# A change to a kernel

A Trainium2 kernel in raw Bass. Each change is traced through the code before it is run; then its result is given, and at the end why.

## The inputs

From the reference program:

~~~python
kernel_name = 'mk_conv_preact_d2_conv_nchw512_r2_324dd7'
~~~

The reference program's inputs, by name, type and shape:

~~~text
x: float32 [4, 256, 32, 32]
L0_conv_h_qkv_w: float32 [256, 384]
L0_conv_h_proj_w: float32 [128, 128]
L0_conv_h_proj_b: float32 [128]
L0_conv_l_q_w: float32 [256, 128]
L0_conv_l_kv_w: float32 [256, 256]
L0_conv_l_proj_w: float32 [128, 128]
L0_conv_l_proj_b: float32 [128]
L1_conv_weight: float32 [256, 256, 3, 3]
L1_conv_bias: float32 [256]
L1_conv_mask_weight: float32 [256]
L1_conv_filter: float32 [256, 1]
~~~

## The kernel

This version passes the check below. Parts that the changes do not touch are left out, as marked.

~~~python
from contextlib import ExitStack
import concourse.bass as bass
from concourse import mybir
F32 = mybir.dt.float32
F32R = mybir.dt.float32r
I32 = mybir.dt.int32
ALU = mybir.AluOpType
ACT = mybir.ActivationFunctionType
AX_X = mybir.AxisListType.X
P = 128
B, C, H, W = 4, 256, 32, 32
KT = C // P
HW = H * W
WS = 2
NW = WS * WS
HG, WG = H // WS, W // WS
G = HG * WG
HALF = 512
HEADS, HD = 4, 32
# ... lines 20 to 23 left out
SM = SC + 2
NB = HW // P
TAPS = 9
PADW = W + 2
# ... lines 28 to 37 left out
SEL_COLS = NW * P
WQ, WK, WV, WLQ, WLK, WLV = (P * i for i in range(6))
WCOLS = 6 * P
LA_SLOT = (0, 1, 2, 0, 1, 2, 0, 1)
ST_SLOT = (0, 1, 0, 1, 1, 2, 0, 1)
# ... lines 43 to 48 stand in the diff
    if not (isinstance(n, int) and n <= 0):
        eng.wait_ge(sem, n)
class Chain:
    def __init__(self, eng, sem, length, image):
        self.eng, self.sem, self.base, self.length, self.n = eng, sem, image * length, length, 0
    def __call__(self, ins):
        self.n += 1
        ins.then_inc(self.sem, 1)
        if self.n < self.length:
            self.eng.wait_ge(self.sem, self.base + self.n)
def build(nc, x, wqkv, whp, wlp, bh, bl, cw, cb, mw, filt, consts, selectors, out):
    with ExitStack() as ctx:
        def sb(name, shape, dt=F32):
            return ctx.enter_context(nc.sbuf_tensor(name, shape, dt))
        def sem(name):
            return ctx.enter_context(nc.semaphore(name))
        xy = sb("xy", [P, B * KT * HW])
        cst = sb("cst", [P, C_ALL])
        sel = sb("sel", [P, NW, P], F32R)
        w_hi = sb("w_hi", [P, KT, WCOLS], F32R)
        w_lo = sb("w_lo", [P, KT, WCOLS], F32R)
        w_out = sb("w_out", [P, 2, P])
        bias = sb("bias", [P, 2])
        cw_hi = sb("cw_hi", [P, KT * TAPS * C], F32R)
        cw_lo = sb("cw_lo", [P, KT * TAPS * C], F32R)
        cbias = sb("cbias", [P, KT])
        mwf = sb("mwf", [P, 3, KT])
# ... lines 76 to 86 stand in the diff
        k_w = sb("k_w", [P, HW])
        v_w = sb("v_w", [P, HW])
        qs = sb("qs", [P, HEADS, HW], F32R)
        ks = sb("ks", [P, HEADS, G], F32R)
# ... lines 91 to 100 stand in the diff
        s_den = sb("s_den", [P, NB, HEADS])
        l_max = sb("l_max", [P, P])
        im_hi = sb("im_hi", [P, KT, PADW * PADW], F32R)
# ... lines 104 to 109 stand in the diff
        rc = sb("rc", [P, KT, 2, H])
        rw = sb("rw", [P, KT, 2, H])
        mu = sb("mu", [P, KT, 2])
        sx = gn[1][:, 2:4]
        cps = ctx.enter_context(nc.psum_tensor("cps", [P, 2, HALF], F32))
        slot = [ctx.enter_context(nc.psum_tensor(f"slot{i}", [P, 2, HALF], F32)) for i in range(3)]
        flat = [s[:].rearrange("p a b -> p (a b)") for s in slot]
        x_in = [sem(f"x_in{b}") for b in range(B)]
        w_in, cw_in, c_in = sem("w_in"), sem("cw_in"), sem("c_in")
        out_done = sem("out_done")
        w_ready = sem("w_ready")
        cw_split = sem("cw_split")
        zeroed = sem("zeroed")
        zeroed_dve = sem("zeroed_dve")
        gn_c = [sem("gn1_c"), sem("gn2_c")]
        gn_pe = [sem("gn1_pe"), sem("gn2_pe")]
        mask_c, soft_c, pool_c = sem("mask_c"), sem("soft_c"), sem("pool_c")
        xhi_ready, xn_ready = sem("xhi_ready"), sem("xn_ready")
        xlo_ready = sem("xlo_ready")
        proj_pe = sem("proj_pe")
        qkv_sb = sem("qkv_sb")
        lq_act, lq_dve = sem("lq_act"), sem("lq_dve")
        lk_act, lk_dve = sem("lk_act"), sem("lk_dve")
        stacked, max_stacked = sem("stacked"), sem("max_stacked")
        prod_ready = sem("prod_ready")
        ssum_pe, ssum_sb = sem("ssum_pe"), sem("ssum_sb")
        stok_pe, sexp = sem("stok_pe"), sem("sexp")
        pt_pe, pt_act = sem("pt_pe"), sem("pt_act")
        la_pe, la_max = sem("la_pe"), sem("la_max")
        lmt_pe, lm_dve = sem("lmt_pe"), sem("lm_dve")
# ... lines 140 to 146 stand in the diff
        msum, masked = sem("msum"), sem("masked")
        im_act, im_dve = sem("im_act"), sem("im_dve")
        conv_pe, conv_out = sem("conv_pe"), sem("conv_out")
# ... lines 150 to 155 stand in the diff
                step(b, False, False)
# ... lines 157 to 176 stand in the diff
                    sp.dma_start(out[bass.ds(b, 1), o].rearrange("b p n -> p (b n)"), img(b, o)).then_inc(out_done, 16)
            def conv_counts(b):
                return [b * GROUPS + 2 * (o + 1) for o in range(KT)]
            def step(b, first, last):
                fixed = first or last
                lo_there, max_there = [n if fixed else sp.snap(n) for n in (b + 1, (b + 1) * 2)]
                if not first:
                    prev = b - 1
                    stored = conv_counts(prev)
                    if not fixed:
                        prev, *stored = [sp.snap(n) for n in (prev, *stored)]
                sp.wait_ge(lk_dve, lo_there)
                for i, (q, k) in enumerate(((lq_hi, lk_hi), (lq_lo, lk_hi), (lq_hi, lk_lo))):
                    to = slice(HD * i, HD * (i + 1))
                    sp.dma_start(ks[to].bitcast(F32), k.bitcast(F32)).then_inc(stacked, 16)
                    sp.dma_start(qs[to].bitcast(F32), q.bitcast(F32)).then_inc(stacked, 16)
# ... lines 193 to 199 stand in the diff
            sp.wait_ge(out_done, B * KT * 16)
        CONST_LOADS = 9 * 16
        STACK, MAX_STACK = 6 * 16, 2 * 16
        @block.gpsimd
        def _(pool):
            def mask_sum(b, pooled):
                pool.wait_ge(mask_c, (b + 1) * N_MASK)
                pool.wait_ge(pool_c, pooled * N_POOL)
                for k in range(KT):
                    nc.gpsimd.tensor_tensor(mask[:, k].rearrange("p (h w) -> p h w", h=H),
                                            rw[:, k, 0].unsqueeze(2).to_broadcast([P, H, W]),
                                            rw[:, k, 1].unsqueeze(1).to_broadcast([P, H, W]),
                                            ALU.add).then_inc(msum, 1)
            def products(b, keys):
                for j in keys:
                    nc.gpsimd.tensor_tensor(
                        qk[:, j].rearrange("p (n w) -> p n w", n=NW),
# ... lines 217 to 248 stand in the diff
                    src = img(b, k).rearrange("p (hg a wg b) -> p a b hg wg", hg=HG, a=WS, wg=WG, b=WS)
                    for t, ready in ((xn_hi, xhi_ready), (xn, xn_ready)):
                        dst = t[:, k].rearrange("p (a b hg wg) -> p a b hg wg", a=WS, b=WS, hg=HG)
                        for a in range(WS):
                            last = nc.scalar.activation(dst[:, a], src[:, a], ACT.Identity,
# ... lines 254 to 269 stand in the diff
                act.wait_ge(pool_c, normalised * N_POOL)
# ... lines 271 to 277 stand in the diff
                    nc.scalar.activation(inner, mask[:, k].rearrange("p (h w) -> p h w", h=H),
                                         ACT.Relu).then_inc(im_act, 1)
            def exp_scores(b, tiles):
                for i in tiles:
                    act.wait_ge(st_pe, b * LT + i + 1)
                    nc.scalar.activation(probs[:, i], flat[ST_SLOT[i]], ACT.Exp, scale=SCALE / NW)\
                        .then_inc(st_exp, 1)
# ... lines 285 to 293 stand in the diff
                act.wait_ge(ssum_pe, b + 1)
                nc.scalar.copy(q_w[:], flat[0]).then_inc(ssum_sb, 1)
                act.wait_ge(soft_c, b * N_SOFT + SOFT_READ)
                nc.scalar.activation(s_exp, s_exp, ACT.Exp, scale=SCALE).then_inc(sexp, 1)
                exp_scores(b, range(LT - NW))
                act.wait_ge(pt_pe, b + 1)
                nc.scalar.copy(p_w, flat[2]).then_inc(pt_act, 1)
                act.wait_ge(pv_dve, b + 1)
# ... lines 302 to 316 stand in the diff
                    for half in range(2):
                        last = nc.vector.bn_stats(s[:, k, half], img(b, k, half * HALF, HALF))
                link(last)
                nc.vector.memset(g[:, 7], 0.0)
                for k in range(KT):
                    last = nc.vector.bn_aggr(m[:, k], s[:, k].rearrange("p a b -> p (a b)"))
# ... lines 323 to 328 stand in the diff
                link(nc.vector.tensor_tensor(g[:, 2], g[:, 0], g[:, 0], ALU.mult))
                link(nc.vector.scalar_tensor_tensor(g[:, 3], g[:, 1], EPS, g[:, 2], ALU.add, ALU.subtract))
                link(nc.vector.tensor_scalar(g[:, 4], g[:, 3], -0.5, None, ALU.mult))
                link(nc.vector.tensor_scalar(g[:, 7].bitcast(I32), g[:, 3].bitcast(I32), 1, None,
                                             ALU.logical_shift_right))
                link(nc.vector.tensor_scalar(g[:, 5].bitcast(I32), g[:, 7].bitcast(I32), -1.0, float(MAGIC),
                                             ALU.mult, ALU.add))
                for _ in range(3):
                    link(nc.vector.tensor_tensor(g[:, 7], g[:, 5], g[:, 5], ALU.mult))
                    link(nc.vector.tensor_tensor(g[:, 7], g[:, 7], g[:, 4], ALU.mult))
                    link(nc.vector.scalar_tensor_tensor(g[:, 5], g[:, 7], 1.5, g[:, 5], ALU.add, ALU.mult))
                link(nc.vector.scalar_tensor_tensor(g[:, 6], g[:, 0], -1.0, g[:, 5], ALU.mult, ALU.mult))
# ... lines 341 to 348 stand in the diff
                    nc.vector.tensor_tensor(xn_lo[:, k], xn[:, k], xn_hi[:, k].bitcast(F32),
                                            ALU.subtract).then_inc(xlo_ready, 1)
                link = Chain(dve, pool_c, N_POOL, b)
                link(nc.vector.tensor_tensor(pool_t, xn[:, :, 0:2 * G], xn[:, :, 2 * G:4 * G], ALU.add))
# ... lines 353 to 364 stand in the diff
                                             cst[:, C_IX:C_IX + H].unsqueeze(1).to_broadcast([P, 2 * KT, H]), ALU.mult))
                link(nc.vector.tensor_reduce(m4, both[1], AX_X, ALU.add))
                link(nc.vector.tensor_tensor(sx[:, 0], mv[1][:, :, 0], g[:, 0], ALU.subtract))
                link(nc.vector.scalar_tensor_tensor(sx[:, 0], sx[:, 0], float(HW), g[:, 5], ALU.mult, ALU.mult))
# ... lines 369 to 384 left out
                assert link.n == N_MASK
            def masked_image(b):
                for k in range(KT):
                    dve.wait_ge(msum, b * KT + k + 1)
# ... lines 389 to 395 stand in the diff
                    nc.vector.scalar_tensor_tensor(inner[1], mask[:, k].rearrange("p (h w) -> p h w", h=H), 0.0,
                                                   inner[0].bitcast(F32), ALU.max, ALU.subtract).then_inc(im_dve, 1)
            def pooled_lo(b):
                dve.wait_ge(lq_act, b + 1)
# ... lines 400 to 411 stand in the diff
                dve.wait_ge(lm_dve, b * 2 + 1)
                nc.vector.tensor_tensor(lm_lo, rows, lm_hi.bitcast(F32), ALU.subtract).then_inc(lm_dve, 1)
            def window_softmax(b):
                link = Chain(dve, soft_c, N_SOFT, b)
# ... lines 416 to 426 left out
            def conv_result(b, groups):
                for g in groups:
                    o, half = divmod(g, 2)
                    dve.wait_ge(conv_pe, b * GROUPS + g + 1)
                    dst = img(b, o, half * HALF, HALF)
                    nc.vector.scalar_tensor_tensor(dst, cps[:, g % 2], cbias[:, o:o + 1], dst, ALU.add,
                                                   ALU.add).then_inc(conv_out, 1)
            def residual(b, k, s):
                dve.wait_ge(out_pe, b * 2 + k + 1)
                y = img(b, k).rearrange("p (hg a wg b) -> p a b hg wg", hg=HG, a=WS, wg=WG, b=WS)
                for n in range(NW):
                    dst = y[:, n // WS, n % WS]
                    last = nc.vector.scalar_tensor_tensor(
# ... lines 440 to 458 stand in the diff
                for j in range(NW):
                    dve.wait_ge(pb_pe, b * NW + j + 1)
                    nc.vector.tensor_tensor(
                        qk[:, j].rearrange("p (n w) -> p n w", n=NW),
                        flat[PB_SLOT[j]].rearrange("p (n w) -> p n w", n=NW),
# ... lines 464 to 510 stand in the diff
            def mm(dst, lhsT, rhs, start, stop):
                return nc.tensor.matmul(dst, lhsT, rhs, start=start, stop=stop)
            def split_mm(dst, lhsT, rhs, start=True, stop=True):
                mm(dst, lhsT[0], rhs[0], start, False)
# ... lines 515 to 518 left out
            class Convolution:
                def __init__(self, b):
                    self.b, self.at = b, 0
                def more(self, n):
                    b = self.b
                    for i in range(self.at, min(self.at + n, GROUPS * CONV_MM)):
                        if i == 0:
                            pe.wait_ge(im_act, (b + 1) * KT)
                            pe.wait_ge(im_dve, (b + 1) * KT)
                        g, m = divmod(i, CONV_MM)
                        if m == 0 and g >= 2:
                            pe.wait_ge(conv_out, b * GROUPS + g - 1)
                        o, half = divmod(g, 2)
                        kt, part = divmod(m, 3)
                        k, tap = divmod(kt, TAPS)
                        dy, dx = divmod(tap, 3)
                        c0 = (k * TAPS + tap) * C + o * P
                        im = (im_hi, im_lo, im_hi)[part][:, k].rearrange("p (h w) -> p h w", h=PADW)
                        y0 = dy + half * (H // 2)
                        ins = mm(cps[:, g % 2].rearrange("p (h w) -> p h w", w=W),
                                 (cw_hi, cw_hi, cw_lo)[part][:, c0:c0 + P],
                                 im[:, y0:y0 + H // 2, dx:dx + W], m == 0, m == CONV_MM - 1)
                        if m == CONV_MM - 1:
# ... lines 542 to 547 stand in the diff
                pe.wait_ge(gn_c[i], b * N_GN + GN_SENT)
                mm(slot[1 + i][:, 0, 0:2 * KT], cst[:, C_GRP:C_GRP + P], mv[i][:].rearrange("p k s -> p (k s)"),
                   True, True).then_inc(gn_pe[i], 1)
            def project(s, c0):
                for i in range(2):
                    for k in range(KT):
                        last = split_mm(slot[s][:, i], (w_hi[:, k, c0:c0 + P], w_lo[:, k, c0:c0 + P]),
                                        (xn_hi[:, k, halves(i)], xn_lo[:, k, halves(i)]), k == 0, k == KT - 1)
                last.then_inc(proj_pe, 1)
            def pooled_scores(b, i):
                h, t = divmod(i, MT)
                for half in range(2):
                    last = mm(slot[ST_SLOT[i]][:, half], ks[0:SM, h, t * P:(t + 1) * P], qs[0:SM, h, halves(half)],
                              True, True)
                last.then_inc(st_pe, 1)
            def by_head(s, lhsT, ready):
                for half in range(2):
                    for t in range(MT):
# ... lines 566 to 592 stand in the diff
                for t in range(MT):
                    m = slice(t * P, (t + 1) * P)
                    for k in range(KT):
# ... lines 596 to 620 stand in the diff
                    for half in range(2):
                        ins = mm(slot[0][HD * j:HD * (j + 1), half], cst[:, C_HEAD:C_HEAD + HD], qk[:, j, halves(half)],
                                 True, True)
                ins.then_inc(ssum_pe, 1)
# ... lines 625 to 632 left out
                pe.wait_ge(max_stacked, (b + 1) * MAX_STACK)
# ... lines 634 to 645 left out
                for j in range(NW):
                    if j < 2:
                        pe.wait_ge(st_exp, b * LT + j + 3)
                    elif j == 3:
                        pe.wait_ge(pv_ready, b * NW + 1)
# ... lines 651 to 654 left out
                pe.wait_ge(pv_ready, b * NW + 2)
                if not last:
                    group_means(b + 1, 0)
                for i in range(LT - NW, LT):
                    if i == 4 and not last:
                        pe.wait_ge(gn_c[0], (b + 1) * N_GN + GN_SENT + 1)
                    elif i in (5, 6):
                        pe.wait_ge(pv_ready, b * NW + i - 2)
# ... lines 663 to 666 left out
                pe.wait_ge(st_exp, (b + 1) * LT)
                by_head(2, lambda t, h: cst[:, C_ONE:C_ONE + HD], lden_pe)
                by_head(0, lambda t, h: lv[:, t, HD * h:HD * (h + 1)], lpv_pe)
                pe.wait_ge(pv_dve, b + 1)
# ... lines 671 to 690 stand in the diff
    c, s = np.zeros((P, C_ALL), np.float32), np.zeros((P, SEL_COLS), np.float32)
    p = np.arange(P)
    c[:, C_ID:C_ID + P] = np.eye(P)
# ... lines 694 to 703 left out
def kernel(x, L0_conv_h_qkv_w, L0_conv_h_proj_w, L0_conv_h_proj_b, L0_conv_l_q_w, L0_conv_l_kv_w, L0_conv_l_proj_w,
# ... lines 705 to 710 left out
    cols = lambda a: np.ascontiguousarray(np.asarray(a).reshape(-1, P).T)
# ... lines 712 to 728 left out
~~~

## The check

Each version is built for the chip and then run in the instruction-level simulator with its race detector on. The run must end, and the outputs must be finite and agree with the reference within bounds. A version can fail by a data race, a semaphore race, a deadlock, NaN or inf, wrong values, a read of memory that it has not written, or a refusal by the build. The simulator fills memory that was never written with NaN and refuses most reads of bytes that still belong to an earlier tile.

## Change 1, to the kernel above

~~~diff
--- before.py
+++ after.py
@@ -43,6 +43,8 @@
 PB_SLOT = (0, 1, 2, 0)
 GROUPS = 2 * KT
 CONV_MM = KT * TAPS * 3
+TAIL_END = 5
+FRONT = (0, 10, 4, 4, 20, 16, 0)
 N_GN, N_MASK, N_SOFT, N_POOL = 20, 17, 7, 4
 GN_SENT, SOFT_READ = 4, 2
 def wait_count(eng, sem, n):
@@ -76,11 +78,7 @@
         xn = sb("xn", [P, KT, HW])
         xn_hi = sb("xn_hi", [P, KT, HW], F32R)
         xn_lo = sb("xn_lo", [P, KT, HW], F32R)
-        hi, lo = (t[:].rearrange("p k n -> p (k n)") for t in (xn_hi, xn_lo))
-        lq_hi, lq_lo = hi[:, 0:HW], lo[:, 0:HW]
-        lk_hi, lk_lo = hi[:, HW:HW + G], lo[:, HW:HW + G]
-        lm_hi, lm_lo = (t[0:NB * HEADS, HW + G:HW + G + P] for t in (hi, lo))
-        p_w = lo[:, 0:HW]
+        p_w = xn_lo[:, 0]
         pool_hi = sb("pool_hi", [P, KT, G], F32R)
         pool_lo = sb("pool_lo", [P, KT, G], F32R)
         q_w = sb("q_w", [P, HW])
@@ -91,10 +89,12 @@
         lv = sb("lv", [P, MT, P])
         probs = sb("probs", [P, LT, HW])
         qk = probs[:, LT - NW:LT, :]
-        raw = probs[:].rearrange("p a b -> p (a b)")
-        raw_cw = raw[:, 0:KT * TAPS * C]
-        raw_sel = raw[:, raw.shape[1] - SEL_COLS:]
-        raw_w = raw[:, KT * TAPS * C:KT * TAPS * C + KT * WCOLS].rearrange("p (k n) -> p k n", k=KT)
+        lq_hi, lq_lo = probs[:, 0].bitcast(F32R), probs[:, 1]
+        lk_hi, lk_lo = probs[:, 2, 0:G].bitcast(F32R), probs[:, 2, G:2 * G]
+        lm_hi, lm_lo = probs[0:NB * HEADS, 3, 0:P].bitcast(F32R), probs[0:NB * HEADS, 3, P:2 * P]
+        raw = qk.rearrange("p a b -> p (a b)")
+        raw_w = raw[:, 0:KT * WCOLS].rearrange("p (k n) -> p k n", k=KT)
+        raw_sel = raw[:, KT * WCOLS:KT * WCOLS + SEL_COLS]
         s_soft = k_w[:].rearrange("p (n j r) -> p n j r", n=NB, j=NW)
         s_exp, s_hi = s_soft[:, :, :, 0:HEADS], s_soft[:, :, :, HEADS:2 * HEADS]
         s_max = sb("s_max", [P, NB, HEADS])
@@ -104,6 +104,9 @@
         im_lo = sb("im_lo", [P, KT, PADW * PADW], F32R)
         mask = sb("mask", [P, KT, HW])
         pool_t, pool_s = mask[:, :, 0:2 * G], mask[:, :, 2 * G:3 * G]
+        first_taps = (TAPS - 1) * C
+        raw_cw = [((0, first_taps), xy[:, (B - KT + k) * KT * HW:][:, 0:first_taps]) for k in range(KT)]
+        raw_cw = [(raw_cw[k], ((first_taps, TAPS * C), mask[:, k, 3 * G:])) for k in range(KT)]
         st = [sb(f"st{i}", [P, KT, 2, 6]) for i in range(2)]
         mv = [sb(f"mv{i}", [P, KT, 2]) for i in range(2)]
         gn = [sb(f"gn{i}", [P, 8, KT]) for i in range(2)]
@@ -140,7 +143,7 @@
         pb_pe, pv_ready = sem("pb_pe"), sem("pv_ready")
         pv_pool, pv_dve = sem("pv_pool"), sem("pv_dve")
         st_pe, st_exp = sem("st_pe"), sem("st_exp")
-        lden_pe, linv_act, linv_dve = sem("lden_pe"), sem("linv_act"), sem("linv_dve")
+        lden_pe, linv = sem("lden_pe"), sem("linv")
         lpv_pe, lnorm = sem("lpv_pe"), sem("lnorm")
         out_pe, y_ready = sem("out_pe"), sem("y_ready")
         yn_ready = sem("yn_ready")
@@ -150,6 +153,11 @@
         block = ctx.enter_context(nc.Block())
         def img(b, k, lo=0, n=HW):
             return xy[:, bass.ds(b * (KT * HW) + (k * HW + lo), n)]
+        def image_before_read(eng, b):
+            if isinstance(b, int) and b == B - 1:
+                eng.wait_ge(conv_pe, b * GROUPS)
+            else:
+                eng.wait_ge(la_pe, (b + 1) * NB + TAIL_END + 1)
         def run(eng, step):
             step(0, True, False)
             with eng.Fori(1, B - 1) as b:
@@ -157,20 +165,22 @@
             step(B - 1, False, True)
         @block.sync
         def _(sp):
-            for b in range(B):
+            def load(b):
                 for k in range(KT):
                     sp.dma_start(img(b, k), x[b, k]).then_inc(x_in[b], 16)
+            for b in range(B - KT):
+                load(b)
                 if b == 0:
                     sp.dma_start(cst[:], consts).then_inc(c_in, 16)
-                    sp.dma_start(raw_sel, selectors).then_inc(c_in, 16)
                     for c0, src in zip((WQ, WLQ, WLK), wqkv):
                         for k in range(KT):
                             sp.dma_start(raw_w[:, k, c0:c0 + src.shape[2]], src[k]).then_inc(w_in, 16)
-                    for dst, src in ((w_out[:, 0], whp), (w_out[:, 1], wlp), (bias[:, 0:1], bh), (bias[:, 1:2], bl),
+                    for dst, src in ((raw_sel, selectors), (w_out[:, 0], whp), (w_out[:, 1], wlp), (bias[:, 0:1], bh), (bias[:, 1:2], bl),
                                      (cbias[:], cb), (mwf[:, 0], mw), (mwf[:, 1], filt)):
                         sp.dma_start(dst, src).then_inc(c_in, 16)
                     for k in range(KT):
-                        sp.dma_start(raw_cw[:, k * TAPS * C:(k + 1) * TAPS * C], cw[k]).then_inc(cw_in, 16)
+                        for (c0, c1), to in raw_cw[k]:
+                            sp.dma_start(to, cw[k][:, c0:c1]).then_inc(cw_in, 16)
             def store(b, counts):
                 for o in range(KT):
                     sp.wait_ge(conv_out, counts[o])
@@ -193,7 +203,11 @@
                 sp.wait_ge(lm_dve, max_there)
                 for i, t in enumerate((lm_hi, lm_lo)):
                     sp.dma_start(qs[SC + i:SC + i + 1].bitcast(F32), t.bitcast(F32)).then_inc(max_stacked, 16)
-                if not first:
+                if first:
+                    for k in range(KT):
+                        sp.wait_ge(cw_split, 2 * KT + 2 * (k + 1))
+                        load(B - KT + k)
+                else:
                     store(prev, stored)
             run(sp, step)
             store(B - 1, conv_counts(B - 1))
@@ -217,32 +231,38 @@
                         q_w[:].rearrange("p (n w) -> p n w", n=NW),
                         k_w[:, j * G:(j + 1) * G].unsqueeze(1).to_broadcast([P, NW, G]),
                         ALU.mult).then_inc(prod_ready, 1)
+            def split_conv_weights():
+                pool.wait_ge(cw_in, 2 * KT * 16)
+                pieces = [(k * TAPS * C, cols, src) for k in range(KT) for cols, src in raw_cw[k]]
+                for base, (c0, c1), src in pieces:
+                    nc.gpsimd.tensor_scalar(cw_hi[:, base + c0:base + c1], src, 1.0, 0.0, ALU.mult,
+                                            ALU.add).then_inc(cw_split, 1)
+                for i, (base, (c0, c1), src) in enumerate(pieces):
+                    pool.wait_ge(cw_split, 2 * KT + i)
+                    nc.gpsimd.tensor_tensor(cw_lo[:, base + c0:base + c1], src, cw_hi[:, base + c0:base + c1].bitcast(F32),
+                                            ALU.subtract).then_inc(cw_split, 1)
             def step(b, first, last):
                 pool.wait_ge(qkv_sb, b * 3 + 2)
                 wait_count(pool, lpv_pe, b)
-                products(b, (0, 1))
-                if not first:
+                products(b, range(NW))
+                if first:
+                    split_conv_weights()
+                else:
                     mask_sum(b - 1, b + 1)
-                products(b, (2, 3))
                 for j in (0, 2):
                     pool.wait_ge(pv_ready, b * NW + j + 2)
                     nc.gpsimd.tensor_tensor(qk[:, j], qk[:, j], qk[:, j + 1], ALU.add).then_inc(pv_pool, 1)
-            for t in (im_hi, im_lo):
+            for k, t in enumerate((im_hi, im_lo)):
+                if k:
+                    pool.wait_ge(zeroed, k)
                 nc.gpsimd.memset(t[:].bitcast(F32), 0.0).then_inc(zeroed, 1)
-            pool.wait_ge(cw_in, KT * 16)
-            nc.gpsimd.tensor_scalar(cw_hi[:], raw_cw, 1.0, 0.0, ALU.mult, ALU.add).then_inc(cw_split, 1)
-            pool.wait_ge(cw_split, 1)
-            nc.gpsimd.tensor_tensor(cw_lo[:], raw_cw, cw_hi[:].bitcast(F32), ALU.subtract).then_inc(cw_split, 1)
-            pool.wait_ge(cw_split, 2)
-            pool.wait_ge(w_ready, 3)
+            pool.wait_ge(w_ready, 5)
             run(pool, step)
             mask_sum(B - 1, B)
         @block.scalar
         def _(act):
             def normalise(b):
                 act.wait_ge(gn_c[0], (b + 1) * N_GN)
-                wait_count(act, stacked, b * STACK)
-                wait_count(act, max_stacked, b * MAX_STACK)
                 wait_count(act, xlo_ready, b * KT)
                 wait_count(act, pool_c, b * N_POOL)
                 for k in range(KT):
@@ -254,16 +274,17 @@
                                                         bias=gn[0][:, 6, k:k + 1], scale=gn[0][:, 5, k:k + 1])
                         last.then_inc(ready, 1)
             def projections(b):
-                wait_count(act, y_ready, b * KT)
-                for i, dst in enumerate((q_w, k_w, v_w)):
-                    act.wait_ge(proj_pe, b * 5 + i + 1)
-                    nc.scalar.copy(dst[:], flat[i]).then_inc(qkv_sb, 1)
-                act.wait_ge(proj_pe, b * 5 + 4)
+                wait_count(act, lpv_pe, b)
+                act.wait_ge(proj_pe, b * 5 + 1)
                 nc.scalar.copy(lq_hi, flat[0]).then_inc(lq_act, 1)
-                act.wait_ge(proj_pe, b * 5 + 5)
+                act.wait_ge(proj_pe, b * 5 + 2)
                 nc.scalar.copy(lk_hi, slot[1][:, 0, 0:G]).then_inc(lk_act, 1)
                 nc.scalar.activation(lv[:].rearrange("p a b -> p (a b)"), slot[1][:, 1, 0:MT * P], ACT.Copy,
                                      scale=1.0 / NW).then_inc(lk_act, 1)
+                wait_count(act, y_ready, b * KT)
+                for i, (s, dst) in enumerate(((2, q_w), (0, k_w), (1, v_w))):
+                    act.wait_ge(proj_pe, b * 5 + i + 3)
+                    nc.scalar.copy(dst[:], flat[s]).then_inc(qkv_sb, 1)
             def conv_input(b, normalised):
                 act.wait_ge(gn_c[1], (b + 1) * N_GN)
                 act.wait_ge(xlo_ready, normalised * KT)
@@ -271,7 +292,7 @@
                 for k in range(KT):
                     nc.scalar.activation(xn[:, k], img(b, k), ACT.Identity, bias=gn[1][:, 6, k:k + 1],
                                          scale=gn[1][:, 5, k:k + 1]).then_inc(yn_ready, 1)
-                wait_count(act, conv_pe, b * GROUPS)
+                image_before_read(act, b)
                 for k in range(KT):
                     act.wait_ge(masked, b * KT + k + 1)
                     inner = im_hi[:, k].rearrange("p (h w) -> p h w", h=PADW)[:, 1:H + 1, 1:W + 1]
@@ -285,9 +306,6 @@
             def step(b, first, last):
                 if first:
                     normalise(b)
-                    act.wait_ge(zeroed, 2)
-                    act.wait_ge(w_ready, 3)
-                    act.wait_ge(cw_split, 2)
                 projections(b)
                 if not first:
                     conv_input(b - 1, b + 1)
@@ -302,15 +320,13 @@
                 exp_scores(b, range(LT - NW, LT))
                 if not last:
                     normalise(b + 1)
-                act.wait_ge(lden_pe, b + 1)
-                nc.scalar.activation(k_w[:], flat[2], ACT.Ln).then_inc(linv_act, 1)
-                act.wait_ge(linv_act, b * 2 + 1)
-                nc.scalar.activation(k_w[:], k_w[:], ACT.Exp, scale=-1.0).then_inc(linv_act, 1)
+                if first:
+                    act.wait_ge(zeroed, 2)
             run(act, step)
             conv_input(B - 1, B)
         @block.vector
         def _(dve):
-            def statistics(b, i):
+            def statistics(b, i, meanwhile=None):
                 link = Chain(dve, gn_c[i], N_GN, b)
                 s, m, g = st[i], mv[i], gn[i]
                 for k in range(KT):
@@ -323,6 +339,8 @@
                 link(last)
                 link(nc.vector.tensor_tensor(g[:, 2], m[:, :, 0], m[:, :, 0], ALU.mult))
                 link(nc.vector.tensor_tensor(m[:, :, 1], m[:, :, 1], g[:, 2], ALU.add))
+                if meanwhile:
+                    meanwhile()
                 dve.wait_ge(gn_pe[i], b + 1)
                 src = slot[1 + i][:, 0, 0:2 * KT].rearrange("p (k s) -> p s k", s=2)
                 link(nc.vector.tensor_copy(g[:, 0:2], src))
@@ -341,8 +359,6 @@
                 assert link.n == N_GN
             def split_input(b):
                 wait_count(dve, proj_pe, b * 5)
-                wait_count(dve, stacked, b * STACK)
-                wait_count(dve, max_stacked, b * MAX_STACK)
                 for k in range(KT):
                     dve.wait_ge(xhi_ready, b * KT + k + 1)
                     dve.wait_ge(xn_ready, b * KT + k + 1)
@@ -353,12 +369,16 @@
                 link(nc.vector.tensor_tensor(pool_s, pool_t[:, :, 0:G], pool_t[:, :, G:2 * G], ALU.add))
                 link(nc.vector.tensor_copy(pool_hi[:], pool_s))
                 link(nc.vector.tensor_tensor(pool_lo[:], pool_s, pool_hi[:].bitcast(F32), ALU.subtract))
+            def line_sums(b):
+                y = xy[:, bass.ds(b * (KT * HW), KT * HW)]
+                nc.vector.tensor_reduce(rc[:, :, 0], y.rearrange("p (k h w) -> p k h w", k=KT, h=H), AX_X, ALU.add)
+                nc.vector.tensor_reduce(rc[:, :, 1], y.rearrange("p (k h w) -> p k w h", k=KT, h=H), AX_X,
+                                        ALU.add).then_inc(mask_c, 1)
             def mask_parts(b):
                 link = Chain(dve, mask_c, N_MASK, b)
+                link.n = 1
+                dve.wait_ge(mask_c, b * N_MASK + 1)
                 g = gn[1]
-                y = xy[:, bass.ds(b * (KT * HW), KT * HW)]
-                nc.vector.tensor_reduce(rc[:, :, 0], y.rearrange("p (k h w) -> p k h w", k=KT, h=H), AX_X, ALU.add)
-                link(nc.vector.tensor_reduce(rc[:, :, 1], y.rearrange("p (k h w) -> p k w h", k=KT, h=H), AX_X, ALU.add))
                 both = [t[:].rearrange("p k s n -> p (k s) n") for t in (rc, rw)]
                 m4 = mu[:].rearrange("p k s -> p (k s)")
                 link(nc.vector.tensor_tensor(both[1], both[0],
@@ -389,7 +409,8 @@
                     dve.wait_ge(yn_ready, b * KT + k + 1)
                     nc.vector.scalar_tensor_tensor(mask[:, k], mask[:, k], -1.0, xn[:, k], ALU.max,
                                                    ALU.mult).then_inc(masked, 1)
-                wait_count(dve, conv_pe, b * GROUPS)
+            def image_lo(b):
+                image_before_read(dve, b)
                 for k in range(KT):
                     dve.wait_ge(im_act, b * KT + k + 1)
                     inner = [t[:, k].rearrange("p (h w) -> p h w", h=PADW)[:, 1:H + 1, 1:W + 1] for t in (im_hi, im_lo)]
@@ -400,12 +421,13 @@
                 nc.vector.tensor_tensor(lq_lo, flat[0], lq_hi.bitcast(F32), ALU.subtract).then_inc(lq_dve, 1)
                 dve.wait_ge(lk_act, b * 2 + 2)
                 nc.vector.tensor_tensor(lk_lo, slot[1][:, 0, 0:G], lk_hi.bitcast(F32), ALU.subtract).then_inc(lk_dve, 1)
-            def maxima(b):
-                for n in range(NB):
+            def maxima(b, blocks):
+                for n in blocks:
                     dve.wait_ge(la_pe, b * NB + n + 1)
                     nc.vector.tensor_reduce(l_max[:, bass.ds(n, HEADS, step=NB)],
                                             flat[LA_SLOT[n]].rearrange("p (h m) -> p h m", h=HEADS), AX_X, ALU.max,
                                             negate=True).then_inc(la_max, 1)
+            def maxima_parts(b):
                 dve.wait_ge(lmt_pe, b + 1)
                 rows = slot[2][0:NB * HEADS, 0, 0:P]
                 nc.vector.tensor_copy(lm_hi, rows).then_inc(lm_dve, 1)
@@ -440,19 +462,25 @@
                         dst, flat[s][:, n * G:(n + 1) * G].rearrange("p (hg wg) -> p hg wg", hg=HG),
                         bias[:, k:k + 1], dst, ALU.add, ALU.add)
                 last.then_inc(y_ready, 1)
+            def masks(b):
+                dve.wait_ge(y_ready, (b + 1) * KT)
+                statistics(b, 1, lambda: line_sums(b))
+            def front(b, first):
+                pooled_lo(b)
+                if not first:
+                    masks(b - 1)
+                maxima(b, range(3))
+                if not first:
+                    mask_parts(b - 1)
+                maxima(b, range(3, 5))
+                if not first:
+                    masked_image(b - 1)
+                maxima(b, range(5, 6))
+                if not first:
+                    image_lo(b - 1)
+                maxima(b, range(6, NB))
+                maxima_parts(b)
             def step(b, first, last):
-                if first:
-                    dve.wait_ge(x_in[0], KT * 16)
-                    statistics(b, 0)
-                    split_input(b)
-                else:
-                    dve.wait_ge(y_ready, b * KT)
-                    statistics(b - 1, 1)
-                    mask_parts(b - 1)
-                pooled_lo(b)
-                if not first:
-                    masked_image(b - 1)
-                maxima(b)
                 window_softmax(b)
                 if not first:
                     conv_result(b - 1, (0,))
@@ -464,47 +492,56 @@
                         v_w[:, j * G:(j + 1) * G].unsqueeze(1).to_broadcast([P, NW, G]),
                         ALU.mult).then_inc(pv_ready, 1)
                 if first:
-                    for i in range(1, B):
-                        dve.wait_ge(x_in[i], KT * 16)
+                    dve.wait_ge(x_in[1], KT * 16)
                 if not last:
                     statistics(b + 1, 0)
                 dve.wait_ge(pv_pool, b * 2 + 2)
                 nc.vector.tensor_tensor(q_w[:], qk[:, 0], qk[:, 2], ALU.add).then_inc(pv_dve, 1)
                 if not first:
                     conv_result(b - 1, (1,))
-                dve.wait_ge(linv_act, (b + 1) * 2)
-                nc.vector.tensor_tensor(v_w[:], flat[2], k_w[:], ALU.mult).then_inc(linv_dve, 1)
-                dve.wait_ge(linv_dve, b * 2 + 1)
-                nc.vector.scalar_tensor_tensor(v_w[:], v_w[:], 2.0, k_w[:], ALU.subtract, ALU.mult).then_inc(linv_dve, 1)
-                dve.wait_ge(linv_dve, (b + 1) * 2)
+                for half in range(2):
+                    h = slice(half * HALF, (half + 1) * HALF)
+                    dve.wait_ge(lden_pe, b * 2 + half + 1)
+                    nc.vector.reciprocal(v_w[:, h], flat[2][:, h]).then_inc(linv, 1)
+                dve.wait_ge(linv, (b + 1) * 2)
                 dve.wait_ge(lpv_pe, b + 1)
-                nc.vector.scalar_tensor_tensor(k_w[:], flat[0], -1.0, v_w[:], ALU.mult, ALU.mult).then_inc(lnorm, 1)
+                nc.vector.tensor_tensor(k_w[:], flat[0], v_w[:], ALU.mult).then_inc(lnorm, 1)
                 residual(b, 0, 1)
-                if not first:
-                    conv_result(b - 1, (2,))
                 residual(b, 1, 2)
                 if not last:
                     split_input(b + 1)
                 if not first:
+                    conv_result(b - 1, (2,))
+                if last:
+                    masks(b)
+                else:
+                    front(b + 1, False)
+                if first:
+                    for i in range(B - KT, B):
+                        dve.wait_ge(x_in[i], KT * 16)
+                else:
                     conv_result(b - 1, (3,))
+            dve.wait_ge(x_in[0], KT * 16)
+            statistics(0, 0)
+            dve.wait_ge(w_in, 3 * KT * 16)
+            nc.vector.tensor_copy(w_hi[:], raw_w).then_inc(w_ready, 1)
+            dve.wait_ge(w_ready, 1)
+            nc.vector.tensor_tensor(w_lo[:], raw_w, w_hi[:].bitcast(F32), ALU.subtract).then_inc(w_ready, 1)
+            split_input(0)
+            dve.wait_ge(c_in, CONST_LOADS)
+            nc.vector.tensor_copy(sel[:].rearrange("p a b -> p (a b)"), raw_sel).then_inc(w_ready, 1)
             nc.vector.memset(l_max[:], 0.0).then_inc(zeroed_dve, 1)
             nc.vector.memset(ks[SC:SM].bitcast(F32), 1.0).then_inc(zeroed_dve, 1)
-            dve.wait_ge(c_in, CONST_LOADS)
-            nc.vector.tensor_copy(sel[:].rearrange("p a b -> p (a b)"), raw_sel).then_inc(w_ready, 1)
-            dve.wait_ge(w_in, 3 * KT * 16)
-            nc.vector.tensor_copy(w_hi[:], raw_w).then_inc(w_ready, 1)
-            dve.wait_ge(w_ready, 2)
-            nc.vector.tensor_tensor(w_lo[:], raw_w, w_hi[:].bitcast(F32), ALU.subtract).then_inc(w_ready, 1)
             nc.vector.scalar_tensor_tensor(mwf[:, 2], mwf[:, 1], 1.0, mwf[:, 0], ALU.is_equal,
                                            ALU.mult).then_inc(w_ready, 1)
             dve.wait_ge(w_ready, 4)
             nc.vector.tensor_scalar(mwf[:, 2], mwf[:, 2], -1.0, None, ALU.mult).then_inc(w_ready, 1)
             dve.wait_ge(w_ready, 5)
+            front(0, True)
             run(dve, step)
-            dve.wait_ge(y_ready, B * KT)
-            statistics(B - 1, 1)
             mask_parts(B - 1)
             masked_image(B - 1)
+            image_lo(B - 1)
             conv_result(B - 1, range(GROUPS))
         @block.tensor
         def _(pe):
@@ -542,6 +579,7 @@
                             ins.then_inc(conv_pe, 1)
                     self.at += n
             class NoConvolution:
+                at = 0
                 def more(self, n):
                     pass
             def group_means(b, i):
@@ -566,27 +604,15 @@
                         for h in range(HEADS):
                             last = mm(slot[s][HD * h:HD * (h + 1), half], lhsT(t, h), probs[:, h * MT + t, halves(half)],
                                       t == 0, t == MT - 1)
-                last.then_inc(ready, 1)
-            def step(b, first, last):
-                conv = NoConvolution() if first else Convolution(b - 1)
-                if first:
-                    pe.wait_ge(c_in, CONST_LOADS)
-                    group_means(b, 0)
-                    pe.wait_ge(w_ready, 5)
-                    pe.wait_ge(gn_c[0], N_GN)
+                    if ready is lden_pe or half == 1:
+                        last.then_inc(ready, 1)
+            def front(b, conv, first=False):
                 pe.wait_ge(xhi_ready, (b + 1) * KT)
                 pe.wait_ge(xlo_ready, (b + 1) * KT)
-                project(0, WQ)
-                wait_count(pe, y_ready, b * KT)
-                project(1, WK)
-                if not first:
-                    group_means(b - 1, 1)
-                    pe.wait_ge(gn_c[1], (b - 1) * N_GN + GN_SENT + 1)
-                project(2, WV)
-                pe.wait_ge(qkv_sb, b * 3 + 1)
                 project(0, WLQ)
-                pe.wait_ge(qkv_sb, b * 3 + 2)
                 pe.wait_ge(pool_c, (b + 1) * N_POOL)
+                if not first:
+                    pe.wait_ge(y_ready, b * KT - 1)
                 for k in range(KT):
                     split_mm(slot[1][:, 0, 0:G], (w_hi[:, k, WLK:WLK + P], w_lo[:, k, WLK:WLK + P]),
                              (pool_hi[:, k], pool_lo[:, k]), k == 0, k == KT - 1)
@@ -596,25 +622,42 @@
                         ins = split_mm(slot[1][:, 1, m], (pool_hi[:, k, m], pool_lo[:, k, m]),
                                        (w_hi[:, k, WLV:WLV + P], w_lo[:, k, WLV:WLV + P]), k == 0, k == KT - 1)
                 ins.then_inc(proj_pe, 1)
+                if not first:
+                    pe.wait_ge(y_ready, b * KT)
+                project(2, WQ)
+                pe.wait_ge(lq_dve, b + 1)
+                project(0, WK)
+                conv.more(FRONT[0])
+                if not first:
+                    pe.wait_ge(qkv_sb, b * 3 + 1)
+                    group_means(b - 1, 1)
+                pe.wait_ge(lk_act, (b + 1) * 2)
+                pe.wait_ge(lk_dve, b + 1)
+                project(1, WV)
+                conv.more(FRONT[1])
                 for n in range(NB):
                     if n == 0:
                         pe.wait_ge(stacked, (b + 1) * STACK)
+                        pe.wait_ge(qkv_sb, b * 3 + 2)
                     elif n == 1:
-                        pe.wait_ge(lk_act, (b + 1) * 2)
+                        pe.wait_ge(qkv_sb, b * 3 + 3)
                     elif n == 2:
-                        pe.wait_ge(qkv_sb, b * 3 + 3)
+                        if not first:
+                            pe.wait_ge(gn_c[1], (b - 1) * N_GN + GN_SENT + 1)
                     else:
                         pe.wait_ge(la_max, b * NB + n - 2)
                     for h in range(HEADS):
                         ins = mm(flat[LA_SLOT[n]][:, h * G:(h + 1) * G], qs[0:SC, h, n * P:(n + 1) * P], ks[0:SC, h],
                                  True, True)
                     ins.then_inc(la_pe, 1)
-                    if n >= 2:
-                        conv.more(7)
+                    if n < TAIL_END:
+                        conv.more(FRONT[2 + n])
                 pe.wait_ge(la_max, (b + 1) * NB)
                 if first:
                     pe.wait_ge(zeroed_dve, 2)
                 nc.tensor.transpose(slot[2][:, 0, 0:P], l_max[:], cst[:, C_ID:C_ID + P]).then_inc(lmt_pe, 1)
+            def step(b, first, last):
+                conv = NoConvolution() if first else Convolution(b - 1)
                 conv.more(6)
                 for j in range(NW):
                     pe.wait_ge(prod_ready, b * NW + j + 1)
@@ -671,20 +714,29 @@
                 for half in range(2):
                     ins = mm(slot[1][:, half], w_out[:, 0], q_w[:, halves(half)], True, True)
                 ins.then_inc(out_pe, 1)
-                conv.more(40)
+                conv.more(30)
                 pe.wait_ge(lnorm, b + 1)
                 for half in range(2):
                     ins = mm(slot[2][:, half], w_out[:, 1], k_w[:, halves(half)], True, True)
                 ins.then_inc(out_pe, 1)
-                conv.more(GROUPS * CONV_MM)
-            pe.wait_ge(zeroed, 2)
-            run_conv_weights = cw_split
+                conv.more((GROUPS - 1) * CONV_MM - conv.at)
+                if not last:
+                    front(b + 1, conv)
+                else:
+                    conv.more(CONV_MM // 2)
+                    pe.wait_ge(y_ready, B * KT)
+                    group_means(b, 1)
+                    conv.more(CONV_MM)
+            pe.wait_ge(c_in, CONST_LOADS)
+            group_means(0, 0)
+            pe.wait_ge(w_ready, 2)
+            pe.wait_ge(gn_c[0], N_GN)
+            front(0, NoConvolution(), first=True)
             step(0, True, False)
-            pe.wait_ge(run_conv_weights, 2)
+            pe.wait_ge(cw_split, 4 * KT)
             with pe.Fori(1, B - 1) as b:
                 step(b, False, False)
             step(B - 1, False, True)
-            group_means(B - 1, 1)
             Convolution(B - 1).more(GROUPS * CONV_MM)
 def constants():
     import numpy as np
~~~

### Trace

1. The diff, in its order.
   - Constants: `TAIL_END = 5`, `FRONT` (7 convolution shares).
   - `lq/lk/lm` move from `xn_hi/xn_lo` into `probs[:, 0..3]`. `raw_w` and `raw_sel` go to `qk`. `raw_cw` goes to `xy` of images 2 and 3 plus the tail of `mask`.
   - `linv_act/linv_dve` become `linv`. `image_before_read` is new, on `la_pe` or `conv_pe`.
   - sync: loads of images 2 and 3 are deferred behind `cw_split`; `store(prev)` moves to the `else`.
   - gpsimd: weights split in 4 pieces, all products before `mask_sum`, chained `zeroed`.
   - scalar: pooled projections first, new slots, Ln/Exp dropped.
   - vector: `line_sums` split off, `front(b + 1)` at the end of `step`, reciprocal, `conv_result(3)` last, new prologue.
   - tensor: `front` moved to the end of the preceding step, the last convolution group spread through it, `lden_pe` per half.

2. Staging space. `first_taps = 8 * 256 = 2048`, and one image in `xy` has `KT * HW = 2048` columns, so the piece fits image 2 + k exactly. The other 256 columns go to `mask[:, k, 768:1024]`; `pool_t` and `pool_s` use 0:768. `raw_w` takes 1536 columns and `raw_sel` 512, within the 4096 of `qk`. No tile grows. This closes.

3. Are the staged weights overwritten early? There are four `cw_in` DMAs, and `pool.wait_ge(cw_in, 2 * KT * 16)` asks for 64. `cw_split` reaches 4 after the high parts, then 5 to 8. The sync engine waits for 6 before loading image 2 and 8 before image 3; both low pieces of k=0 are done at 6. The vector engine waits for `x_in[2]` and `x_in[3]` at the end of step 0, before `statistics(2, 0)` in step 1. For the parts staged in `xy`, closed by those waits.

4. Constants. `c_in`: `cst`, then `raw_sel`, two `w_out`, two `bias`, `cbias`, two `mwf`: 9 loads, matching `CONST_LOADS`. `w_ready` goes 1, 2 for the high/low weights, 3 for `sel`, 4 and 5 for `mwf`. PE needs only 2 for `project`, and gpsimd waits for 5 before it overwrites `qk`. This closes.

5. Are `probs[0..3]` free when `lq_hi` is written for image b? `wait_count(act, lpv_pe, b)` follows all reads of image b-1. The exponentials come later, after `st_pe`, and PE has by then waited for `stacked` and `max_stacked`, so the DMA reads are complete. This closes.

6. Slots in `front(b)`. LQ goes to slot 0 after `lnorm`; LK/LV go to slot 1 after `y_ready >= 2b-1`; WQ goes to slot 2 after `y_ready >= 2b`. WK goes to slot 0 after `lq_dve`; WV to slot 1 after `lk_act` and `lk_dve`. The copies expect `proj_pe` +3 in slot 2, +4 in slot 0, +5 in slot 1, which matches. Scores n=0 wait `qkv_sb` +2, n=1 wait +3, n=2 wait for the group-mean copy. All match.

7. `line_sums` adds the first `mask_c` increment of the image, and `mask_parts` starts at `link.n = 1` after waiting for `b * N_MASK + 1`; the total stays 17. The reciprocal waits `b*2 + half + 1` on `lden_pe`, incremented once per half. Half 0 and half 1 of slot 2 are different banks, so PE may write one while the vector engine reads the other. The sign of `lnorm` is right, since both minus signs went together.

8. Convolution shares. `CONV_MM = 2*9*3 = 54`, and `FRONT` sums to 0+10+4+4+20+16+0 = 54. Before `front`, PE runs `conv.more((GROUPS - 1) * CONV_MM - conv.at)`, up to 162. In the front, 10 run before the `n` loop, then 4 after n=0, 4 after n=1, 20 after n=2, 16 after n=3. So group 3 of the convolution ends only after score block n=3. `image_before_read` waits for block n=5, which covers that. As a read of the image buffers this closes.

9. Who else needs group 3? The sync engine does. In its step b: `prev = b - 1`, `stored = conv_counts(prev)`, that is `[prev*4+2, prev*4+4]`. `store` runs `sp.wait_ge(conv_out, counts[o])` for both. Question: can `conv_out` reach the second count before sync must issue more stacking DMAs?
   - Sync step 0: stacks image 0 (`stacked` = 96), its maxima, then the deferred loads.
   - Sync step 1: stacks image 1 (`stacked` = 192), its maxima, then `store(0, [2, 4])`, with waits for `conv_out >= 2` and then `>= 4`.
   - PE step 1 has `conv = Convolution(0)`. At its end it reaches 162 matmuls, groups 0 to 2, then calls `front(2, conv)`, where 10 matmuls of group 3 run.
   - At n=0 PE executes `pe.wait_ge(stacked, (2 + 1) * STACK)`, which is 288. The other 44 matmuls of group 3 stand behind this wait.
   - `stacked` is 192. The next 96 come only from sync step 2, behind `store(0, ...)`.

10. Can anything else supply the fourth `conv_out`? It is incremented only in `conv_result`. `conv_result(0, (3,))` stands at the end of vector step 1, after `front(2, False)`, and itself waits `conv_pe >= 4`. `front(2)` in turn waits `la_pe >= 17` in `maxima(b, range(3))`, which needs PE past n=0. So `conv_out` stays at 3. The DMA queue has nothing outstanding that could raise `stacked`.

    The cycle is: sync waits `conv_out >= 4`; that waits on group 3; PE waits `stacked >= 288`; that waits on sync's next step. No timing opens it. The old order ran all 216 matmuls before the next image's scores, so the store could complete first.

11. Earlier stops? In step 0, `NoConvolution` runs and sync has no store. `front(1)` needs `stacked >= 192`, issued in sync step 1 before its store. Image 1 is stacked, and convolution 0 starts after `im_act` and `im_dve`, both produced in or beside `front(1)`. The shares in the left-out middle lines cannot be counted, so whether they also block `conv_result(0)` or `conv_result(1)` is open; that too would be a hang, not another class.

12. A second concern: `conv_result(b-2, (3,))` now follows `image_lo(b-1)`, so `im_dve` no longer orders that read of `cps[:, 1]` before group 1 of the next convolution. The first such case is Convolution(1) in step 2, beyond the stall. Whether a softmax wait covers it depends on left-out lines.

13. Ranking: the sync/PE cycle is certain on every schedule and is reached at the end of the first loop trip, before the possible `cps` overlap. The forecast is a hang, with sync at `conv_out >= 4` and PE at `stacked >= 288`.

Verdict before the run: it deadlocks (chance of passing: 4 in 100).

### Result

The version deadlocked.

~~~text
DeadlockException: Deadlock detected!
simulate(): machine quiescent with 6 timeline(s) still parked — deadlock:
  Core 0: SP waits for DVE, DVE waits for PE, PE waits for SP.
  The program has branches, so an instruction said to be still to come may never run.
  Core 0: SP is stuck at I-2970 (FusedRegOps, just before kernel.py:187): conv_out (Sem159) is 3 and must be >= 4. DVE I-880 (TensorScalarPtr, kernel.py:454) adds 1 on each pass of its loop, and DVE is stuck in that loop at I-1242; 11 more instructions would add to it.
  Core 0: DVE is stuck at I-1242 (TensorReduce, kernel.py:427): la_pe (Sem137) is 16 and must be >= 17. PE I-2303 (Matmult, kernel.py:549) would add 1, but comes 4 instructions after I-2298, where PE is stuck; 7 more instructions would add to it.
  Core 0: PE is stuck at I-2298 (RegisterAlu, just before kernel.py:549): stacked (Sem128) is 192 and must be >= 288. SP I-99 (DMACopy, kernel.py:201) adds 16 on each pass of its loop, and SP is stuck in that loop at I-2970; 11 more instructions would add to it.
  Core 0: ACT is stuck at I-2979 (FusedRegOps, just before kernel.py:299): la_pe (Sem137) is 16 and must be >= 22. PE I-2303 (Matmult, kernel.py:549) would add 1, but comes 4 instructions after I-2298, where PE is stuck; 7 more instructions would add to it.
  Core 0: PL is stuck at I-2972 (FusedRegOps, just before kernel.py:223): mask_c (Sem116) is 18 and must be >= 34. DVE I-1174 (TensorReduce, kernel.py:375) adds 1 on each pass of its loop, and DVE is stuck in that loop at I-1242; 33 more instructions would add to it.
~~~

## Trying a fix

Steps 9 and 10 found it: SP holds at `conv_out` 3 of 4, DVE at `la_pe` 16 of 17, PE at `stacked` 192 of 288. Sync must issue the stack for `front(b + 1)` before `store(prev, stored)`; moving it there keeps the convolution share inside `front`.

~~~diff
--- before.py
+++ after.py
@@ -188,7 +188,13 @@
             def conv_counts(b):
                 return [b * GROUPS + 2 * (o + 1) for o in range(KT)]
+            def stack(there):
+                sp.wait_ge(lk_dve, there)
+                for i, (q, k) in enumerate(((lq_hi, lk_hi), (lq_lo, lk_hi), (lq_hi, lk_lo))):
+                    to = slice(HD * i, HD * (i + 1))
+                    sp.dma_start(ks[to].bitcast(F32), k.bitcast(F32)).then_inc(stacked, 16)
+                    sp.dma_start(qs[to].bitcast(F32), q.bitcast(F32)).then_inc(stacked, 16)
             def step(b, first, last):
                 fixed = first or last
-                lo_there, max_there = [n if fixed else sp.snap(n) for n in (b + 1, (b + 1) * 2)]
+                lo_there, max_there = [n if fixed else sp.snap(n) for n in (b + 2, (b + 1) * 2)]
                 if not first:
                     prev = b - 1
@@ -196,9 +202,4 @@
                     if not fixed:
                         prev, *stored = [sp.snap(n) for n in (prev, *stored)]
-                sp.wait_ge(lk_dve, lo_there)
-                for i, (q, k) in enumerate(((lq_hi, lk_hi), (lq_lo, lk_hi), (lq_hi, lk_lo))):
-                    to = slice(HD * i, HD * (i + 1))
-                    sp.dma_start(ks[to].bitcast(F32), k.bitcast(F32)).then_inc(stacked, 16)
-                    sp.dma_start(qs[to].bitcast(F32), q.bitcast(F32)).then_inc(stacked, 16)
                 sp.wait_ge(lm_dve, max_there)
                 for i, t in enumerate((lm_hi, lm_lo)):
@@ -208,6 +209,9 @@
                         sp.wait_ge(cw_split, 2 * KT + 2 * (k + 1))
                         load(B - KT + k)
-                else:
+                if not last:
+                    stack(lo_there)
+                if not first:
                     store(prev, stored)
+            stack(1)
             run(sp, step)
             store(B - 1, conv_counts(B - 1))
~~~

Sync now stacks image 0 before its loop and image b + 1 within step b, ahead of the store of image b - 1. In step 1 `stacked` reaches 288, so PE can finish group 3. The count `b + 2` on `lk_dve` still orders each stack after the old operands' readers. The main risk is the overlap on `cps[:, 1]` of step 12, hidden so far, since group 1 has no direct wait for the preceding image's last `conv_result`. Chance of passing: 70 in 100.

The patched version passed the check.

The run confirms that the cycle is gone and that, in the simulator, no race shows on `cps[:, 1]`; the patched version was not run on a chip. The patch cures the fault. The store of tile 0, which needs only `prev * 4 + 2`, now stands behind `stack(lo_there)`. That store alone could be put ahead of the stack, since its groups finish before `front(b + 1)`.

## Why change 1 failed

The rule comes from the code and the message: a wait cannot end if the increment that it needs stands behind another engine's wait for the waiting engine's own later work. Before the change PE ran all 216 matmuls of a convolution before it needed the next image's stack. A chip would hang too: the debugging page of the Trainium skill names unsatisfiable semaphore waits as a cause of hangs.

The trace in hindsight. Steps 9 and 10 decided it, and both hold. Step 11's doubt about the unseen convolution shares is settled: three results were collected before the stall. Step 12's doubt about `cps[:, 1]` lay past the stall. The patched version leaves the waits of PE and the vector engine as they were, runs through the later convolutions and shows no race, so a wait of PE likely orders that read before group 1. The printed waits for `st_exp` and `pv_ready` in PE's next step depend on vector work that comes after that read; whether group 1 starts behind them depends on the convolution shares in the left-out lines.

To carry over. When a producer's tail is moved behind the next iteration's first wait, follow that wait to the issuing engine and check that its in-order stream does not first wait for the moved tail's result.
